# A change to a kernel

A Trainium2 kernel in raw Bass. Each change is traced through the code before it is run; then its result is given, and at the end why.

## The inputs

From the reference program:

~~~python
kernel_name = 'mk_perceiver_d2_seqx_r2_3d34b5'
~~~

The reference program's inputs, by name, type and shape:

~~~text
x: float32 [8, 64, 512]
ctx_1024: float32 [8, 1601, 512]
L0_xattn_q_w: float32 [512, 512]
L0_xattn_q_b: float32 [512]
L0_xattn_k_w: float32 [512, 512]
L0_xattn_k_b: float32 [512]
L0_xattn_v_w: float32 [512, 512]
L0_xattn_v_b: float32 [512]
L0_xattn_o_w: float32 [512, 512]
L0_xattn_o_b: float32 [512]
L0_attn_Wq: float32 [512, 1024]
L0_attn_Wk: float32 [512, 1024]
L0_attn_Wv: float32 [512, 1024]
L0_attn_Wo: float32 [1024, 512]
L0_attn_bo: float32 [512]
L0_ffn_w_gate: float32 [1408, 512]
L0_ffn_w_up: float32 [1408, 512]
L0_ffn_w_down: float32 [512, 1408]
L1_xattn_Wq: float32 [512, 512]
L1_xattn_bq: float32 [512]
L1_xattn_Wk: float32 [512, 512]
L1_xattn_bk: float32 [512]
L1_xattn_Wv: float32 [512, 512]
L1_xattn_bv: float32 [512]
L1_xattn_Wo: float32 [512, 512]
L1_xattn_bo: float32 [512]
L1_xattn_rel_k_table: float32 [65, 32]
L1_xattn_rel_v_table: float32 [65, 32]
L1_attn_ln1_g: float32 [512]
L1_attn_ln1_b: float32 [512]
L1_attn_ln2_g: float32 [512]
L1_attn_ln2_b: float32 [512]
L1_attn_time_decay: float32 [512]
L1_attn_time_first: float32 [512]
L1_attn_time_mix_k: float32 [512]
L1_attn_time_mix_v: float32 [512]
L1_attn_time_mix_r: float32 [512]
L1_attn_att_Wk: float32 [512, 512]
L1_attn_att_Wv: float32 [512, 512]
L1_attn_att_Wr: float32 [512, 512]
L1_attn_att_Wo: float32 [512, 512]
L1_attn_cm_k: float32 [512]
L1_attn_cm_r: float32 [512]
L1_attn_ffn_Wk: float32 [2048, 512]
L1_attn_ffn_Wr: float32 [512, 512]
L1_attn_ffn_Wv: float32 [512, 2048]
L1_ffn_Win: float32 [512, 64]
L1_ffn_bin_: float32 [64]
L1_ffn_W1: float32 [64, 16]
L1_ffn_b1: float32 [64, 16]
L1_ffn_W2: float32 [64, 16]
L1_ffn_b2: float32 [64]
L1_ffn_Wout: float32 [64, 512]
L1_ffn_bout: float32 [512]
~~~

## The kernel

This version passes the check below. Parts that the changes do not touch are left out, as marked.

~~~python
from contextlib import ExitStack
import numpy as np
import concourse.bass as bass
from concourse import mybir
from concourse.alu_op_type import AluOpType as ALU
ACT = mybir.ActivationFunctionType
AX = mybir.AxisListType
F32 = mybir.dt.float32
F32R = mybir.dt.float32r
U32 = mybir.dt.uint32
P = 128
B, SQ, D = 8, 64, 512
SK = 1601
TOK = B * SQ
NT = TOK // P
KC = D // P
# ... lines 17 to 21 left out
HID = 4 * D
HC = HID // P
# ... lines 24 to 26 left out
    def __init__(self, eng, sem, base=0):
        self.eng, self.sem, self.n, self.base = eng, sem, 0, base
# ... lines 29 to 36 left out
class Region:
    def __init__(self, nc, at):
        self.nc, self.at, self.placed = nc, -(-at // 32) * 32, {}
    def tensor(self, name, shape, dt=F32):
        t = self.nc.alloc_sbuf_tensor_at(name, shape, dt, offset=self.at)
        self.placed[name] = (self.at, shape)
        self.at += -(-4 * int(np.prod(shape[1:])) // 32) * 32
        return t
    def rounded(self, name):
        at, shape = self.placed[name]
        return self.nc.alloc_sbuf_tensor_at(name + "_r", shape, F32R, offset=at)
# ... lines 48 to 67 left out
    def vector(self, dve, ch, src, dst):
        for t in range(NT):
            self.moments(ch, t, src)
        for t in range(NT):
            self.apply(dve, t, src, dst)
# ... lines 73 to 78 left out
    def tensor(self, pe, t, bank, src, ident):
        pe.wait_ge(self.tile_ready, t + 1)
        for c in range(KC):
            last = self.nc.tensor.transpose(bank[:, c * P:(c + 1) * P], src[:, t, c * P:(c + 1) * P], ident)
        last.then_inc(self.transposed, 1)
# ... lines 84 to 86 left out
def linear_to_tokens(nc, bank, xt, t, w, n0, n1, chunks=KC):
    for c in range(chunks):
        last = nc.tensor.matmul(bank[:, 0:n1 - n0], xt[:, c, t * P:(t + 1) * P], w[:, c, n0:n1],
                                start=(c == 0), stop=(c == chunks - 1))
    return last
def linear_to_features(nc, bank, w, g, xt, chunks=KC):
# ... lines 93 to 95 left out
def local_projections(nc, sem, s):
    with ExitStack() as ctx:
# ... lines 98 to 106 left out
        kv_ps, kv_out, q_ps, q_out = sem("kv_ps"), sem("kv_out"), sem("q_ps"), sem("q_out")
# ... lines 108 to 110 left out
        bank = s.bank
# ... lines 112 to 211 left out
def small_attention(nc, sem, s, name, dh, scale, mask, w_out, out_bias, prefetch, at, nm, pt_at=None, beside=None):
    with ExitStack() as ctx:
# ... lines 214 to 224 left out
        s_ps, s_free, shifted, exped, p_ready = (sem(name + n) for n in ("s_ps", "s_free", "shifted", "exped", "p_ready"))
        pt_ps, pt_out, o_ps, o_out, y_ps, x_done = (sem(name + n) for n in ("pt_ps", "pt_out", "o_ps", "o_out", "y_ps", "x_done"))
        xb_ready, dv = sem(name + "xb_ready"), sem(name + "dve_step")
        bank = s.bank
# ... lines 229 to 353 left out
def split_product(nc, bank, parts, chunks=KC):
    (w_hi, w_lo), (x_hi, x_lo) = parts
# ... lines 356 to 361 left out
def self_projections(nc, sem, s, nm):
    with ExitStack() as ctx:
        bq_zero = sem("bq1_zero")
        names = "k_ps k_out q_ps q_out v_ps v_out xt_hi xt_lo k_hi k_lo q_hi q_lo v_hi v_lo"
        S = {n: sem("b3_" + n) for n in names.split()}
        bank = s.bank
# ... lines 368 to 405 left out
        def _(act):
            def rounded(n, g):
                nc.scalar.copy(hi[n][:, :, group(g)], whole[n][:, :, group(g)]).then_inc(S[n + "_hi"], 1)
# ... lines 409 to 461 left out
        self.divided, self.rounded, self.done = (sem(name + "_" + n) for n in ("divided", "rounded", "done"))
# ... lines 463 to 498 left out
    def vector(self, dve, ch, count):
        for n in range(self.started, min(self.started + count, self.CHUNKS)):
            if n % (self.CHUNKS // 2) == 0:
                dve.wait_ge(self.s.loaded["wg" if n == 0 else "wu"], 16)
            self.fp4.divide(dve, ch, n, self.chunk(n))
            self.started = n + 1
            for k in range(self.CHUNKS):
                if k >= self.BY_POOL and (k + 2 == n or (n == self.CHUNKS - 1 and k + 2 > n)):
                    self.fp4.join(dve, self.nc.vector, k, self.chunk(k))
# ... lines 508 to 512 left out
def fp4_layer(nc, sem, s, nm, after):
# ... lines 514 to 531 left out
    bank = s.bank
# ... lines 533 to 539 left out
    flat = lambda w: w[:].rearrange("p r n -> p (r n)")
# ... lines 541 to 562 left out
    with nc.Block() as block:
# ... lines 564 to 632 left out
        def _(pe):
# ... lines 634 to 641 left out
            for kind, k in ORDER:
# ... lines 643 to 645 left out
                elif kind == "gu":
# ... lines 647 to 651 left out
                    linear_to_tokens(nc, bank(2 + k % 2), s.XT, t, wgT, a, b).then_inc(g_ps, 1)
                    linear_to_tokens(nc, bank(4 + k % 2), s.XT, t, wuT, a, b).then_inc(u_ps, 1)
                else:
# ... lines 655 to 657 left out
                    linear_to_tokens(nc, bank(6 + k % 2), hT, k, wdT, 0, D, IC).then_inc(y_ps, 1)
# ... lines 659 to 688 left out
VISITS_OF = [range(p * NCH, (p + 1) * NCH) for p in range(B + 1)]
UNITS = [[u for q in VISITS_OF[p] for u in units_of_visit(q)] for p in range(B + 1)]
ORDER = [u for units in UNITS for u in units]
NUMBER = {u: n for n, u in enumerate(ORDER)}
def on_dve(unit):
    kind, q, b, c, j = unit
    return kind == "k" and (c == 0 or (b == B - 1 and c == 1))
# ... lines 696 to 700 left out
def period(p):
    slots = 2 * len(UNITS[p])
    at = [[] for _ in range(slots + 8)]
    put = lambda slot, item: at[min(slot, slots + 7)].append(item)
    if p == B - 1:
        turns, lag, scored, spread = (lambda j: 16 + j // 2), 1, (21, 22, 24, 25, 27, 28, slots, slots), 31
    elif p == B:
# ... lines 708 to 710 left out
    if p >= 1:
        for kt in range(P_GROUPS):
            put(max(turns(2 * kt + 1) + lag, 2 * kt + 4 if p == B else 0), ("p", kt))
# ... lines 714 to 721 left out
        out += sorted(at[slot], key=lambda item: "ptrs".index(item[0]))
        if slot < slots:
            out.append(("u", slot))
    if p >= 1:
# ... lines 726 to 732 stand in the diff
    m = Region(nc, s.after_base)
    wv_hi, wv_lo = m.tensor("wv_hi", [P, KC, D], F32R), m.tensor("wv_lo", [P, KC, D], F32R)
    ctx_raw = [m.tensor(f"ctx_raw{r}", [P, KC, (FIRST_EVEN, CH)[r]]) for r in range(2)]
    ctx_hi = [m.tensor(f"ctx_hi{r}", [P, KC, (FIRST_EVEN, CH)[r]], F32R) for r in range(2)]
    ctx_lo = [m.rounded(f"ctx_raw{r}") for r in range(2)]
    K = [m.tensor(f"K{r}", [P, KC, (FIRST_EVEN, CH, CH)[r]]) for r in range(3)]
# ... lines 739 to 749 stand in the diff
    sel = m.tensor("sel", [PAIRS, OCT, P])
    relk, relv = m.tensor("relk", [P, SKEW]), m.tensor("relv", [EDGE, 2 * DH])
    kbias = m.tensor("kbias", [P, KC])
    one = m.tensor("one", [P, 1])
# ... lines 754 to 758 left out
    t6 = Region(nc, s.b6_free)
    rel_out = [t6.tensor(f"rel_out{r}", [P, OCT, 4, SKEW]) for r in range(2)]
    tv_last, bq = t6.tensor("tv_last", [P, DH]), t6.tensor("bq", [P, KC])
    zeros = t6.tensor("zeros", [P, PAIRS * SQ])
    assert s.late_end <= e_at <= s.b6_at and t6.at <= e_at + 4 * PAIRS * SK
    wk = Region(nc, s.xn_at)
# ... lines 765 to 774 stand in the diff
    o_all = bank(BANK_O)[:, 0:KC * SQ]
    def wait_copied(eng, unit):
        if unit[0] == "v":
            eng.wait_ge(S["v_out"], V_NTH[unit])
        elif on_dve(unit):
# ... lines 780 to 788 left out
    def wait_k_free(eng, b, c):
        if c == NCH - 1:
            eng.wait_ge(S["s_ps"], len(S_JOBS) * b + 4)
        elif b >= 1:
            eng.wait_ge(S["s_ps"], len(S_JOBS) * (b - 1) + (2, 8, 6)[c])
    def load_ctx(sp, q):
        b, c, _ = VISITS[q]
        r = q % 2
        if q >= 2:
            wait_projected(sp, q - 2)
# ... lines 799 to 804 stand in the diff
        sp.wait_ge(rel_stored[b % 2], 16 * (b // 2 + 1))
        for p in range(PAIRS):
            at = rel_scr[b, p]
            skewed = bass.AP(at.tensor, at.offset + SQ - 1, [[SQ * SKEW, 2], [SKEW - 1, SQ], [1, EDGE]])
            sp.dma_start(corr[:, p, :], skewed).then_inc(corr_loaded, 16)
    def exchange_near(sp, b):
        for o in range(OCT):
            sp.wait_ge(S["exped"], PAIRS * b + 4 * o + 4)
            if b >= 1 and o == 0:
                sp.wait_ge(S["near_loaded"], 16 * PAIRS * b)
            sp.dma_start(p_scr[4 * o:4 * o + 4, :, SQ:SKEW].rearrange("a p k -> p a k"),
                         E[:, 4 * o:4 * o + 4, 0:EDGE]).then_inc(S["e_stored"], 16)
        sp.wait_ge(S["e_stored"], 32 * (b + 1))
        if b >= 1:
            sp.wait_ge(S["t_ps"], T_GROUPS * b)
        for p in range(PAIRS):
            at = p_scr[p]
            skewed = bass.AP(at.tensor, at.offset + 1, [[SQ * SKEW, 2], [SKEW + 1, SQ], [1, EDGE]])
            sp.dma_start(near[:, p, :], skewed).then_inc(S["near_loaded"], 16)
    with nc.Block() as block:
        @block.sync
        def _(sp):
            load_ctx(sp, 0)
            load_ctx(sp, 1)
            sp.dma_start(bq[:], s.dram["b3q"]).then_inc(S["l_small"], 16)
            sp.dma_start(kbias[:], s.dram["b3k"]).then_inc(S["l_small"], 16)
            sp.dma_start(vbias[:], s.dram["b3v"].partition_broadcast(P)).then_inc(S["l_small"], 16)
            sp.dma_start(relk[:], s.dram["relk"]).then_inc(S["l_small"], 16)
            sp.dma_start(relv[:], s.dram["relv"]).then_inc(S["l_small"], 16)
            sp.dma_start(tv_last[:], s.dram["relv_last"].partition_broadcast(P)).then_inc(S["l_small"], 16)
            sp.dma_start(sel[:], s.dram["sel"]).then_inc(S["l_small"], 16)
# ... lines 836 to 853 stand in the diff
                        load_corr(sp, p + 1)
            for q in range(len(VISITS) - 2, len(VISITS)):
                wait_projected(sp, q)
            for n in ("w3o", "b3o", "vecs", "awk", "awv", "awr", "awo", "fwr"):
                src = s.dram[n].partition_broadcast(P) if n == "b3o" else s.dram[n]
                sp.dma_start(s.late[n][:], src).then_inc(s.loaded[n], 16)
        @block.gpsimd
        def _(pool):
            nc.gpsimd.memset(one[:], 1.0).then_inc(S["one_set"], 1)
            nc.gpsimd.memset(zeros[:], 0.0).then_inc(S["zeroed"], 1)
            pool.wait_ge(S["one_set"], 1)
            for q in range(len(VISITS)):
# ... lines 866 to 869 left out
                nc.gpsimd.tensor_tensor(ctx_hi[r][:, :, 0:n], ctx_raw[r][:, :, 0:n],
                                        one[:].unsqueeze(1).broadcast_to([P, KC, n]), ALU.mult).then_inc(S["split_hi"], 1)
                pool.wait_ge(S["split_hi"], q + 1)
                nc.gpsimd.tensor_tensor(ctx_lo[r][:, :, 0:n], ctx_raw[r][:, :, 0:n], ctx_hi[r][:, :, 0:n].bitcast(F32),
                                        ALU.subtract).then_inc(S["split_lo"], 1)
        @block.tensor
        def _(pe):
# ... lines 877 to 882 left out
            def half_unit(unit, second):
                kind, q, b, c, j = unit
                n, r = NUMBER[unit], q % 2
                dst = bank(4 + n % 2)
                if not second:
# ... lines 888 to 892 left out
                    if q == 0:
                        pe.wait_ge(S["v_lo"], 1)
                        if kind == "k":
                            pe.wait_ge(S["k_lo"], KC)
# ... lines 897 to 908 left out
                if second:
                    last.then_inc(S[kind + "_ps"], 1)
# ... lines 911 to 924 left out
            def scores(b, job):
# ... lines 926 to 930 left out
                if b == 0 and job == 0:
                    pe.wait_ge(S["rel_out_act"], 2 * B)
                    pe.wait_ge(S["rel_out_dve"], 2 * B)
                else:
                    pe.wait_ge(S["s_out"], 4 * (b * len(S_JOBS) + job))
# ... lines 936 to 940 left out
                last.then_inc(S["s_ps"], 1)
            def turn(b, j):
                last_batch = b == B - 1
                dst = bank((BANK_T, 0, 1)[j % 3] if last_batch else BANK_T)
                if j == 0:
                    pe.wait_ge(S["r_out"], 2 * b)
                    if last_batch:
                        pe.wait_ge(S["s_out"], 4 * B * len(S_JOBS))
                else:
                    pe.wait_ge(S["et_out"], T_GROUPS * b + max(j - 2 if last_batch else j, 0))
                kt, o = divmod(j, 2)
                if kt < KT_TILES:
                    k0, n = keys_of_tile(kt)
                    pe.wait_ge(S["exped"], PAIRS * b + 4 * o + 4)
                    src = lambda p: E[:, p, k0:k0 + n]
                else:
                    n = EDGE
                    pe.wait_ge(S["near_loaded"], 16 * PAIRS * (b + 1))
                    src = lambda p: near[:, p, :]
                for r in range(4):
                    last = nc.tensor.transpose(dst[0:n, r * P:(r + 1) * P], src(4 * o + r), s.ident[:])
                last.then_inc(S["t_ps"], 1)
            def weigh(b, kt):
                pe.wait_ge(S["et_out"], T_GROUPS * b + 2 * kt + 2)
                if kt == 0:
                    pe.wait_ge(S["normed"], b)
# ... lines 967 to 979 left out
                last.then_inc(S["pv_done"], 1)
            def spread_inverse(b, step):
                if step == 0:
                    pe.wait_ge(S["et_out"], T_GROUPS * (b + 1))
                    pe.wait_ge(S["inverted"], b + 1)
                    last = nc.tensor.transpose(bank(BANK_T)[0:PAIRS, 0:P], inverse[:], s.ident[:])
                else:
                    pe.wait_ge(S["r_out"], 2 * b + 1)
# ... lines 988 to 990 left out
                last.then_inc(S["r_ps"], 1)
            for p, ba, items in PERIODS:
                for kind, k in items:
                    if kind == "u":
                        half_unit(UNITS[p][k // 2], k % 2)
                        if p == 0 and k % 2 and k // 2 < B:
                            relative(k // 2)
                    elif kind == "s":
                        scores(p, k)
                    elif kind == "t":
                        turn(ba, k)
                    elif kind == "p":
                        weigh(ba, k)
                    elif kind == "r":
                        spread_inverse(ba, k)
        @block.scalar
        def _(act):
# ... lines 1008 to 1015 left out
            for g in range(KC):
                nc.scalar.copy(wk_hi[:, g], raw_k[:, g]).then_inc(S["k_hi"], 1)
# ... lines 1018 to 1025 left out
            def relative_copy(b):
# ... lines 1027 to 1029 left out
                for r in range(2):
                    nc.scalar.copy(rel_out[b % 2][:, :, r, :],
                                   bank(r)[:, 0:OCT * SKEW].rearrange("p (o k) -> p o k", o=OCT)).then_inc(S["rel_out_act"], 1)
            def turned(b, j):
                kt = j // 2
                n = EDGE if kt == KT_TILES else keys_of_tile(kt)[1]
                src = bank((BANK_T, 0, 1)[j % 3] if b == B - 1 else BANK_T)
# ... lines 1037 to 1042 stand in the diff
                if b >= 1:
                    act.wait_ge(S["inverted"], b)
                for p in range(PAIRS):
                    nc.scalar.activation(E[:, p, :], E[:, p, :], ACT.Exp, scale=scale, bias=peak[:, p:p + 1],
                                         accum_out=total[:, p:p + 1]).then_inc(S["exped"], 1)
            def inverse_copy(b, step):
                act.wait_ge(S["r_ps"], 2 * b + step + 1)
                if step == 0:
                    nc.scalar.copy(inverse_rows[:], bank(BANK_T)[0:PAIRS, 0:P]).then_inc(S["r_out"], 1)
                else:
# ... lines 1053 to 1060 stand in the diff
                            k_copy(unit)
                        if p == 0 and k // 2 < B:
                            relative_copy(k // 2)
                    elif kind == "t":
                        turned(ba, k)
                    elif kind == "s" and k == len(S_JOBS) - 1:
                        exponentials(p)
                    elif kind == "r":
                        inverse_copy(ba, k)
        @block.vector
        def _(dve):
# ... lines 1072 to 1076 left out
            v.tensor_tensor(wv_lo[:], raw_v[:], wv_hi[:].bitcast(F32), ALU.subtract).then_inc(S["v_lo"], 1)
# ... lines 1078 to 1082 left out
            ch.add(v.tensor_tensor(relk[:, 0:SKEW - 1], relk[:, 0:SKEW - 1],
                                   relk[:, SKEW - 1:SKEW].broadcast_to([P, SKEW - 1]), ALU.subtract))
            ch.link(v.tensor_tensor(relv[:].rearrange("p (h d) -> p h d", h=2), relv[:].rearrange("p (h d) -> p h d", h=2),
                                    over(tv_last[0:EDGE, 0:DH], 1, 2), ALU.subtract))
            dve.wait_ge(S["bias_ready"], KC)
            v.memset(relk[:, SKEW - 1:SKEW], 0.0).then_inc(S["relk_ready"], 1)
            for g in range(KC):
                dve.wait_ge(S["k_hi"], g + 1)
                v.tensor_tensor(wk_lo[:, g], raw_k[:, g], wk_hi[:, g].bitcast(F32), ALU.subtract).then_inc(S["k_lo"], 1)
# ... lines 1092 to 1098 left out
            def v_copy(unit):
# ... lines 1100 to 1102 left out
                if at >= V_RING:
                    ob, okt = divmod(at - V_RING, KT_TILES)
                    dve.wait_ge(S["pv_done"], ob * P_GROUPS + okt + 1)
# ... lines 1106 to 1114 left out
            def score_copies(b, job):
                c, o = S_JOBS[job]
                k0, n = keys_of_chunk(c)
                dve.wait_ge(S["s_ps"], b * len(S_JOBS) + job + 1)
                if b >= 1:
                    dve.wait_ge(S["t_ps"], T_GROUPS * (b - 1) + 2 * (tiles_of_chunk(c)[-1] + 1))
                if c == 0:
                    dve.wait_ge(corr_loaded, 16 * PAIRS * (b + 1))
                    dve.wait_ge(S["e_stored"], 32 * b)
                    first = s.PS[:, 0:4, 0:EDGE]
                    v.tensor_tensor(first, first, corr[:, 4 * o:4 * o + 4, :], ALU.add).then_inc(S["corrected"], 1)
                    dve.wait_ge(S["corrected"], OCT * b + o + 1)
                if b == 0 and job == 0:
                    for r in range(2):
                        dve.wait_ge(rel_stored[r], 16 * (B // 2))
                    dve.wait_ge(S["p_zeroed"], 16)
                    dve.wait_ge(S["k_lo"], KC)
                    dve.wait_ge(S["q_out"], KC)
                for r in range(4):
                    p = 4 * o + r
                    v.tensor_scalar(E[:, p, k0:k0 + n], bank(r)[:, 0:n], 1.0, None, ALU.mult, ALU.max,
                                    accum_out=tops[:, p, c:c + 1]).then_inc(S["s_out"], 1)
                if job == len(S_JOBS) - 1:
                    dve.wait_ge(S["s_out"], 4 * (b + 1) * len(S_JOBS))
                    ch.link(v.tensor_reduce(peak[:], tops[:], AX.X, ALU.max))
                    v.tensor_scalar(peak[:], peak[:], -scale, None, ALU.mult).then_inc(S["peaked"], 1)
            def invert(b):
                dve.wait_ge(S["exped"], PAIRS * (b + 1))
                if b >= 1:
                    dve.wait_ge(S["r_ps"], 2 * b - 1)
                v.reciprocal(inverse[:], total[:]).then_inc(S["inverted"], 1)
# ... lines 1146 to 1155 stand in the diff
                            v_copy(unit)
                        elif on_dve(unit):
                            k_copy(unit)
                        if p == 0 and k // 2 < B:
                            relative_copy(k // 2)
                    elif kind == "s":
                        score_copies(p, k)
                    elif kind == "t" and k == 6:
                        invert(ba)
                    elif kind == "norm":
                        normalise(ba)
def late_weights(nc, s):
    m = Region(nc, s.after_base)
    s.x0, s.vecs, s.fwr = m.tensor("x0", [P, NT, D]), m.tensor("vecs", [P, len(VECS), KC]), m.tensor("fwr", [P, KC, D])
    s.after_x0 = m.at
    s.aw = {n: m.tensor(n, [P, KC, D]) for n in ("awk", "awv", "awr", "awo")}
    s.after_aw = m.at
    s.w3o, s.b3o = m.tensor("w3o", [P, KC, D]), m.tensor("b3o", [P, D])
    s.late = {"w3o": s.w3o, "b3o": s.b3o, "vecs": s.vecs, "fwr": s.fwr, **s.aw}
    s.late_end = m.at
# ... lines 1176 to 1181 stand in the diff
    y_ps, x_done, xb = (sem("b8_" + n) for n in ("y_ps", "x_done", "xb"))
    bank = s.bank
# ... lines 1184 to 1190 stand in the diff
            for t in range(NT):
                linear_to_tokens(nc, bank(4 + t), s.YT, t, wo, 0, D).then_inc(y_ps, 1)
        @block.gpsimd
        def _(pool):
            pool.wait_ge(s.loaded["b3o"], 16)
# ... lines 1196 to 1218 left out
VECS = ("ln1_g", "ln1_b", "mix_k", "mix_v", "mix_r", "first", "decay", "ln2_g", "ln2_b", "cm_k", "cm_r")
# ... lines 1220 to 1222 left out
class Turned:
    def __init__(self, nc, sem, s, name, vec, gain, bias):
        self.nc, self.s, self.gain, self.bias = nc, s, vec(gain), vec(bias)
        self.turned, self.ready, self.diff = (sem(name + n) for n in ("turned", "ready", "diff"))
    def tensor(self, pe, nm):
        s = self.s
        pe.wait_ge(nm.tile_ready, NT)
        for c in range(KC):
            for t in range(NT):
                last = self.nc.tensor.transpose(s.bank(c)[:, t * P:(t + 1) * P], s.XN[:, t, c * P:(c + 1) * P], s.ident[:])
            last.then_inc(self.turned, 1)
    def scalar(self, act, xa):
        for c in range(KC):
            act.wait_ge(self.turned, c + 1)
            self.nc.scalar.activation(xa[:, c, :, 1:], self.s.bank(c).rearrange("p (b q) -> p b q", b=B), ACT.Identity,
                                      bias=self.bias[:, c:c + 1], scale=self.gain[:, c:c + 1]).then_inc(self.ready, 1)
    def pool(self, pool, xa, diff):
        self.nc.gpsimd.memset(xa[:, :, :, 0:1], 0.0).then_inc(self.diff, 1)
        pool.wait_ge(self.diff, 1)
        for c in range(KC):
            pool.wait_ge(self.ready, c + 1)
            self.nc.gpsimd.tensor_tensor(diff[:, c], xa[:, c, :, 1:], xa[:, c, :, 0:SQ], ALU.subtract).then_inc(self.diff, 1)
    def vector(self, dve, xa, diff, mixes, mixed):
        for mix, out in mixes:
            for c in range(KC):
                dve.wait_ge(self.diff, c + 2)
                self.nc.vector.scalar_tensor_tensor(out[:, c], diff[:, c], mix[:, c:c + 1], xa[:, c, :, 0:SQ],
                                                    ALU.mult, ALU.add).then_inc(mixed, 1)
def time_mix(nc, sem, s, nm, after):
    m = Region(nc, s.after_aw)
    vec = lambda n: s.vecs[:, VECS.index(n), :]
# ... lines 1254 to 1256 left out
    xa, diff = padded("xa"), batched("diff")
    xk, xv, xr = batched("xk"), batched("xv"), batched("xr")
    kp, vp, gate, top, fade = padded("kp"), padded("vp"), batched("gate"), padded("top"), padded("fade")
# ... lines 1260 to 1267 left out
    tr = Turned(nc, sem, s, "b9_", vec, "ln1_g", "ln1_b")
    names = ("mixed k_ps v_ps r_ps k_in v_in gate_in pads dve_step decay_exp top_done a_dve a_pool "
             "exps num_pool out_done gated y_ps x_done").split()
    S = {n: sem("b9_" + n) for n in names}
    bank = s.bank
    row = lambda ap: ap.rearrange("p b q -> p (b q)")
    with nc.Block() as block:
        @block.tensor
        def _(pe):
# ... lines 1277 to 1287 left out
            for t in range(NT):
                pe.wait_ge(S["v_in"], KC)
                linear_to_tokens(nc, bank(t), gate[:].rearrange("p c b q -> p c (b q)"), t, w["awo"], 0, D).then_inc(S["y_ps"], 1)
        @block.scalar
        def _(act):
            act.wait_ge(s.loaded["vecs"], 16)
            nc.scalar.activation(wneg[:], vec("decay"), ACT.Exp).then_inc(S["decay_exp"], 1)
            tr.scalar(act, xa)
            split = lambda b: b.rearrange("p (b q) -> p b q", b=B)
            for o in range(KC):
                act.wait_ge(S["k_ps"], o + 1)
                nc.scalar.copy(kp[:, o, :, 1:], split(bank(4 + o))).then_inc(S["k_in"], 1)
            for o in range(KC):
# ... lines 1301 to 1305 left out
                nc.scalar.copy(vp[:, o, :, 1:], split(bank(o))).then_inc(S["v_in"], 1)
            for o in range(KC):
                act.wait_ge(S["r_ps"], o + 1)
                nc.scalar.activation(gate[:, o], split(bank(4 + o)), ACT.Sigmoid).then_inc(S["gate_in"], 1)
        @block.gpsimd
        def _(pool):
# ... lines 1312 to 1314 left out
            for o in range(KC):
                pool.wait_ge(S["top_done"], 2 * o + 2)
                nc.gpsimd.tensor_tensor(p1[:, o], top[:, o, :, 0:SQ], p_now[:, o % 2], ALU.subtract).then_inc(S["a_pool"], 1)
                nc.gpsimd.tensor_tensor(p4[:, o, :, 1:], kp[:, o, :, 1:], top[:, o, :, 1:], ALU.subtract).then_inc(S["a_pool"], 1)
            for o in range(KC):
                pool.wait_ge(S["exps"], 4 * o + 4)
                pool.wait_ge(S["v_in"], o + 1)
                nc.gpsimd.tensor_tensor(row(top[:, o]), row(p4[:, o]), row(vp[:, o]), ALU.mult).then_inc(S["num_pool"], 1)
                nc.gpsimd.tensor_tensor(out_now[:, o, :, 1:], p2[:, o], vp[:, o, :, 1:], ALU.mult).then_inc(S["num_pool"], 1)
            for o in range(KC):
                pool.wait_ge(S["gate_in"], o + 1)
                pool.wait_ge(S["out_done"], o + 1)
                nc.gpsimd.tensor_tensor(gate[:, o], num[:, o], gate[:, o], ALU.mult).then_inc(S["gated"], 1)
# ... lines 1328 to 1330 left out
        def _(dve):
            ch = Chain(dve, S["dve_step"])
            v = nc.vector
            dve.wait_ge(s.loaded["vecs"], 16)
            dve.wait_ge(S["decay_exp"], 1)
            ch.link(v.tensor_scalar(wneg[:], wneg[:], -1.0, None, ALU.mult))
            for o in range(KC):
                ch.add(v.tensor_copy(row(fade[:, o]), wneg[:, o:o + 1].broadcast_to([P, B * PADDED])))
            ch.sync()
            ch.link(v.memset(fade[:, :, :, 0:1], RESET))
            tr.vector(dve, xa, diff, ((vec("mix_k"), xk), (vec("mix_v"), xv), (vec("mix_r"), xr)), S["mixed"])
            dve.wait_ge(S["pads"], 4)
            def exponents(o):
# ... lines 1344 to 1348 left out
                first, past, now = vec("first")[:, o:o + 1], top[:, o, :, 0:SQ], top[:, o, :, 1:]
# ... lines 1350 to 1352 left out
                v.scalar_tensor_tensor(p2[:, o], k, first, p_now[:, o % 2], ALU.add, ALU.subtract).then_inc(S["a_dve"], 1)
                v.scalar_tensor_tensor(p3[:, o, :, 1:], past, wneg[:, o:o + 1], now, ALU.add, ALU.subtract).then_inc(S["a_dve"], 1)
            def sums(o):
                dve.wait_ge(S["exps"], 4 * o + 4)
                dve.wait_ge(S["a_pool"], 2 * (2 + o % 2) + 2)
                ch.link(v.tensor_tensor_scan(row(sum_1[:, o]), row(p3[:, o]), row(p4[:, o]), 0.0, ALU.mult, ALU.add))
                ch.add(v.tensor_tensor(den[:, o % 2], p1[:, o], sum_1[:, o, :, 0:SQ], ALU.mult))
                dve.wait_ge(S["num_pool"], 2 * o + 2)
                ch.link(v.tensor_tensor_scan(row(sum_v[:, o]), row(p3[:, o]), row(top[:, o]), 0.0, ALU.mult, ALU.add))
                ch.add(v.tensor_tensor(num[:, o], p1[:, o], sum_v[:, o, :, 0:SQ], ALU.mult))
# ... lines 1363 to 1365 left out
                v.tensor_tensor(num[:, o], num[:, o], den[:, o % 2], ALU.mult).then_inc(S["out_done"], 1)
# ... lines 1367 to 1373 left out
                dve.wait_ge(S["x_done"], t + 1)
                after.moments(ch, t, s.x0)
                after.apply(dve, t, s.x0, s.XN)
def channel_mix(nc, sem, s, nm, after):
# ... lines 1378 to 1420 stand in the diff
                after.pool(pool, t)
# ... lines 1422 to 1430 stand in the diff
                for w, x in ((fwk_hi[:], xk_hi[:]), (fwk_hi[:], xk_lo[:]), (fwk_lo[:], xk_hi[:])):
                    for c in range(KC):
# ... lines 1433 to 1444 stand in the diff
                for x, w in ((hidden_hi, fwv_hi[:]), (hidden_hi, fwv_lo[:]), (hidden_lo, fwv_hi[:])):
                    for g in range(HC):
                        last = nc.tensor.matmul(bank(4 + t), x[:, g, t * P:(t + 1) * P], w[:, g, :], start=(k == 0), stop=(k == 3 * HC - 1))
                        k += 1
                last.then_inc(S["kv_ps"], 1)
# ... lines 1450 to 1498 stand in the diff
                    rest_of_hidden(g - 1)
            rest_of_hidden(HC - 1)
            for t in range(NT):
                out = flat(y[:])[:, t]
                dve.wait_ge(S["kv_ps"], t + 1)
                dve.wait_ge(S["gate_in"], t + 1)
                dve.wait_ge(S["x_sum"], t + 1)
                ch.link(v.tensor_tensor(out, bank(4 + t), gate[:, t, :], ALU.mult))
# ... lines 1507 to 1510 left out
def kan_layer(nc, sem, s, nm):
    HALF = KAN_I // 2
    m = Region(nc, s.after_x0)
    win, wout, bout = s.kan["win"], s.kan["wout"], s.kan["bout"]
    kan = s.kan["kan"]
    loaded = s.loaded["kan"]
    w1, b1, w2 = kan[:, 0:HALF], kan[:, HALF:2 * HALF], kan[:, 2 * HALF:3 * HALF]
    unit, inner, acc = m.tensor("unit", [P, TOK]), m.tensor("inner", [P, 3, TOK]), m.tensor("acc", [P, TOK])
    S = {n: sem("b11_" + n) for n in "u_ps unit inner acc xb y_ps x_done stored".split()}
    bank = s.bank
    with nc.Block() as block:
        @block.sync
        def _(sp):
            for t in range(NT):
                sp.wait_ge(S["x_done"], t + 1)
                sp.dma_start(s.out[:, t, :], s.X[:, t, :]).then_inc(S["stored"], 16)
            sp.wait_ge(S["stored"], 16 * NT)
        @block.gpsimd
        def _(pool):
            pool.wait_ge(loaded, 64)
# ... lines 1531 to 1533 left out
        def _(pe):
# ... lines 1535 to 1537 left out
            pe.wait_ge(loaded, 64)
# ... lines 1539 to 1554 left out
        def _(dve):
            for i in range(HALF):
                dve.wait_ge(S["inner"], i + 1)
                if i == 0:
                    nc.vector.tensor_scalar(acc[:], inner[:, 0, :], w2[:, 0:1], kan[:, 3 * HALF + 1:3 * HALF + 2],
                                            ALU.mult, ALU.add).then_inc(S["acc"], 1)
                else:
                    dve.wait_ge(S["acc"], i)
                    nc.vector.scalar_tensor_tensor(acc[:], inner[:, i % 3, :], w2[:, i:i + 1], acc[:], ALU.mult, ALU.add).then_inc(S["acc"], 1)
# ... lines 1564 to 1569 left out
def perceiver_kernel(nc, dram, out):
    s = Shared()
    s.dram, s.out = dram, out
    with ExitStack() as kept:
        sem = lambda name: kept.enter_context(nc.semaphore(name))
        s.PS = kept.enter_context(nc.psum_tensor("PS", [P, 8, D], F32))
        s.bank = lambda i: s.PS[:, i, :]
# ... lines 1577 to 1584 left out
        s.w, s.loaded = {}, {}
# ... lines 1586 to 1671 left out
def kernel(**inputs):
# ... lines 1673 to 1676 left out
    dram = {n: nc.dram_tensor("in_" + n, a.shape, mybir.dt.from_np(a.dtype), kind="ExternalInput").ap()
# ... lines 1678 to 1682 left out
~~~

## The check

Each version is built for the chip and then run in the instruction-level simulator with its race detector on. The run must end, and the outputs must be finite and agree with the reference within bounds. A version can fail by a data race, a semaphore race, a deadlock, NaN or inf, wrong values, a read of memory that it has not written, or a refusal by the build. The simulator fills memory that was never written with NaN and refuses most reads of bytes that still belong to an earlier tile. The race detector takes semaphore waits and drains, with what follows from them, as order. Queue order serves between TensorE's matmuls and transposes, except in the row-tile case below; on another engine it does not order a compute instruction's write after an earlier compute instruction's read, whatever the distance. It also counts as data races, when nothing orders them, two engines on one PSUM bank and 32-partition quadrant, reads included; two matmuls from different row tiles of one tiling mode into one bank and quadrant; and two Pool instructions in which different Q7 cores both read or both write the same 16 partitions, the cores being counted from each operand's start partition. A wait on an engine's compute instruction covers its earlier compute instructions. Most reads of SBUF or PSUM bytes last written under another tensor's name are refused, padding included.

## Change 1, to the kernel above

~~~diff
--- before.py
+++ after.py
@@ -726,7 +726,10 @@
         out += [("norm", 0)]
     return out
 PERIODS = [(p, p - 1, period(p)) for p in range(B + 1)]
+PIECES, PIECE_RING = 2 * HC, 4
+PIECES_AFTER = [range(i * PIECES // len(UNITS[0]), (i + 1) * PIECES // len(UNITS[0])) for i in range(len(UNITS[0]))]
 def cross_attention(nc, sem, s, nm):
+    s.split_scr = nc.dram_tensor("split_scr", [2, PIECES, P, D], F32, kind="Internal").ap()
     rel_scr = nc.dram_tensor("rel_scr", [B, PAIRS, P, SKEW], F32, kind="Internal").ap()
     p_scr = nc.dram_tensor("p_scr", [PAIRS, P, SKEW], F32, kind="Internal").ap()
     bank = s.bank
@@ -739,11 +742,16 @@
     K.append(K[1])
     e_at = m.at
     E = m.tensor("E", [P, PAIRS, SK])
+    et_at = m.at
     ET = m.tensor("ET", [P, ET_RING, D])
     corr = m.tensor("corr", [P, PAIRS, EDGE])
     near = m.tensor("near", [P, PAIRS, EDGE])
     qT = m.tensor("qT", [P, KC, TOK])
+    yt_at = m.at
     s.YT = m.tensor("YT", [P, KC, TOK])
+    over_et, over_yt = Region(nc, et_at), Region(nc, yt_at)
+    piece_raw = over_et.tensor("piece_raw", [P, PIECE_RING, D])
+    piece_lo, piece_hi = over_et.rounded("piece_raw"), over_yt.tensor("piece_hi", [P, PIECE_RING, D], F32R)
     vbias = m.tensor("vbias", [P, D])
     spread = m.tensor("spread", [P, OCT * P])
     inverse, inverse_rows = m.tensor("inverse", [P, PAIRS]), m.tensor("inverse_rows", [PAIRS, P])
@@ -765,10 +773,12 @@
     wk_hi, wk_lo = wk.tensor("wk_hi", [P, KC, D], F32R), wk.tensor("wk_lo", [P, KC, D], F32R)
     names = ("l_small zeroed p_zeroed one_set q_ps q_out v_hi v_lo k_hi k_lo dve_step bias_ready relk_ready "
              "split_hi split_lo k_ps v_ps k_out_act k_out_dve v_out rel_ps rel_out_act rel_out_dve "
-             "s_ps corrected s_out peaked exped t_ps et_out pv_done r_ps r_out inverted normed e_stored near_loaded").split()
+             "s_ps corrected s_out peaked exped t_ps et_out pv_done r_ps r_out inverted normed piece_hi piece_lo e_stored near_loaded").split()
     S = {n: sem("x_" + n) for n in names}
     ctx_loaded = [sem(f"x_ctx_loaded{r}") for r in range(2)]
     corr_loaded = sem("x_corr_loaded")
+    piece_loaded = [sem(f"x_piece_loaded{r}") for r in range(PIECE_RING)]
+    piece_stored = [sem(f"x_piece_stored{r}") for r in range(PIECE_RING)]
     rel_stored = [sem(f"x_rel_stored{r}") for r in range(2)]
     scale = DH ** -0.5
     BANK_T, BANK_O = 6, 7
@@ -799,6 +809,20 @@
         src = s.dram["ctx_first"][b] if c == 0 else s.dram["ctx"][b, c - 1]
         n = FIRST_EVEN if c == 0 else CH
         sp.dma_start(ctx_raw[r][:, :, 0:n], src).then_inc(ctx_loaded[r], 16)
+    def load_piece(sp, i):
+        r = i % PIECE_RING
+        if i >= PIECE_RING:
+            sp.wait_ge(piece_stored[r], 32 * (i // PIECE_RING))
+        src = s.dram["fwk"][:, i].rearrange("p c n -> p (c n)") if i < HC else s.dram["fwv"][:, i - HC]
+        sp.dma_start(piece_raw[:, r, :], src).then_inc(piece_loaded[r], 16)
+    def store_piece(sp, i):
+        r = i % PIECE_RING
+        sp.wait_ge(S["piece_hi"], i + 1)
+        sp.dma_start(s.split_scr[0, i], piece_hi[:, r, :].bitcast(F32)).then_inc(piece_stored[r], 16)
+        sp.wait_ge(S["piece_lo"], i + 1)
+        sp.dma_start(s.split_scr[1, i], piece_lo[:, r, :].bitcast(F32)).then_inc(piece_stored[r], 16)
+        if i + PIECE_RING < PIECES:
+            load_piece(sp, i + PIECE_RING)
     def load_corr(sp, b):
         if b >= 1:
             sp.wait_ge(S["corrected"], OCT * b)
@@ -836,18 +860,31 @@
             sp.wait_ge(S["zeroed"], 1)
             sp.dma_start(p_scr[:, :, 0:SQ].rearrange("a p k -> p a k"),
                          zeros[:].rearrange("p (a k) -> p a k", k=SQ)).then_inc(S["p_zeroed"], 16)
+            for i in range(PIECE_RING):
+                load_piece(sp, i)
             for b in range(B):
                 sp.wait_ge(S["rel_out_act"], 2 * (b + 1))
                 sp.wait_ge(S["rel_out_dve"], 2 * (b + 1))
                 sp.dma_start(rel_scr[b].rearrange("a p k -> p a k"),
                              rel_out[b % 2][:].rearrange("p o r k -> p (o r) k")).then_inc(rel_stored[b % 2], 16)
+                for i in PIECES_AFTER[b]:
+                    store_piece(sp, i)
             load_corr(sp, 0)
             sp.wait_ge(S["p_zeroed"], 16)
+            stored = PIECES_AFTER[B - 1][-1] + 1
             for p, ba, items in PERIODS:
                 for c in range(NCH):
                     q = p * NCH + c
                     if 2 <= q:
                         load_ctx(sp, q)
+                    if p == 0 and c >= 2:
+                        for i in range(stored, stored + 7):
+                            store_piece(sp, i)
+                        stored += 7
+                    if p == 1 and c < 2:
+                        for i in range(stored, (stored + PIECES) // 2 if c == 0 else PIECES):
+                            store_piece(sp, i)
+                        stored = (stored + PIECES) // 2
                     if ba >= 0 and c == {B - 1: 3, B: 2}.get(p, 1):
                         exchange_near(sp, ba)
                     if c == 3 and p + 1 < B:
@@ -1037,6 +1074,9 @@
                 act.wait_ge(S["t_ps"], T_GROUPS * b + j + 1)
                 if b * P_GROUPS + kt >= 2:
                     act.wait_ge(S["pv_done"], b * P_GROUPS + kt - 1)
+                elif j == 0:
+                    for r in range(PIECE_RING):
+                        act.wait_ge(piece_stored[r], 32 * (PIECES // PIECE_RING))
                 nc.scalar.copy(ET[0:n, j % ET_RING, :], src[0:n, :]).then_inc(S["et_out"], 1)
             def exponentials(b):
                 act.wait_ge(S["peaked"], b + 1)
@@ -1053,8 +1093,15 @@
                     if b >= 1:
                         act.wait_ge(S["normed"], b)
                     nc.scalar.copy(spread[:], bank(BANK_T)[:, 0:OCT * P]).then_inc(S["r_out"], 1)
+            def piece_round(i):
+                r = i % PIECE_RING
+                act.wait_ge(piece_loaded[r], 16 * (i // PIECE_RING + 1))
+                nc.scalar.copy(piece_hi[:, r, :], piece_raw[:, r, :]).then_inc(S["piece_hi"], 1)
             for p, ba, items in PERIODS:
                 for kind, k in items:
+                    if p == 0 and kind == "u" and k % 2:
+                        for i in PIECES_AFTER[k // 2]:
+                            piece_round(i)
                     if kind == "u" and k % 2:
                         unit = UNITS[p][k // 2]
                         if unit[0] == "k" and not on_dve(unit):
@@ -1146,10 +1193,21 @@
             def normalise(b):
                 dve.wait_ge(S["r_out"], 2 * (b + 1))
                 dve.wait_ge(S["pv_done"], P_GROUPS * (b + 1))
+                if b == 0:
+                    for r in range(PIECE_RING):
+                        dve.wait_ge(piece_stored[r], 32 * (PIECES // PIECE_RING))
                 v.tensor_tensor(s.YT[:, :, b * SQ:(b + 1) * SQ], o_all.rearrange("p (g q) -> p g q", g=KC),
                                 spread[:].rearrange("p (g q) -> p g q", g=KC), ALU.mult).then_inc(S["normed"], 1)
+            def piece_rest(i):
+                r = i % PIECE_RING
+                dve.wait_ge(S["piece_hi"], i + 1)
+                v.tensor_tensor(piece_lo[:, r, :], piece_raw[:, r, :], piece_hi[:, r, :].bitcast(F32),
+                                ALU.subtract).then_inc(S["piece_lo"], 1)
             for p, ba, items in PERIODS:
                 for kind, k in items:
+                    if p == 0 and kind == "u" and k % 2:
+                        for i in PIECES_AFTER[k // 2]:
+                            piece_rest(i)
                     if kind == "u" and k % 2:
                         unit = UNITS[p][k // 2]
                         if unit[0] == "v":
@@ -1176,6 +1234,7 @@
     s.b8 = Region(nc, nc.sbuf_usable_end // 32 * 32 - 4 * HC * KC * P)
     s.fwk_at = s.b8.at
     s.fwk = s.b8.tensor("fwk", [P, HC, KC, P])
+    s.fwk_lo = s.b8.rounded("fwk")
 def cross_output(nc, sem, s, nm, nm2):
     wo, bo = s.w3o, s.b3o
     dv = sem("b8_dve_step")
@@ -1184,7 +1243,8 @@
     with nc.Block() as block:
         @block.sync
         def _(sp):
-            sp.dma_start(s.fwk[:], s.dram["fwk"]).then_inc(s.loaded["fwk"], 16)
+            sp.dma_start(s.fwk_lo[:].bitcast(F32).rearrange("p g c n -> p g (c n)"),
+                         s.split_scr[1, 0:HC].rearrange("g p n -> p g n")).then_inc(s.loaded["fwk"], 16)
         @block.tensor
         def _(pe):
             pe.wait_ge(s.loaded["w3o"], 16)
@@ -1378,43 +1438,42 @@
     m = Region(nc, s.after_x0)
     vec = lambda n: s.vecs[:, VECS.index(n), :]
     fwk = s.fwk
-    fwk_lo, fwk_hi = s.b8.rounded("fwk"), m.tensor("fwk_hi", [P, HC, KC, P], F32R)
+    fwk_lo, fwk_hi = s.fwk_lo, m.tensor("fwk_hi", [P, HC, KC, P], F32R)
     grouped = lambda x: x.rearrange("p g c n -> p g (c n)")
     hidden, hidden_lo = grouped(fwk[:]), grouped(fwk_lo[:])
     hidden_hi = grouped(fwk_hi[:])
     fwv, fwv_hi = m.tensor("fwv", [P, HC, D]), m.tensor("fwv_hi", [P, HC, D], F32R)
     fwv_lo = m.rounded("fwv")
+    GROUP = HC // 4
     xa, diff = m.tensor("xa2", [P, KC, B, PADDED]), m.tensor("diff2", [P, KC, B, SQ])
     xr, gate = m.tensor("xr2", [P, KC, B, SQ]), m.tensor("gate2", [P, NT, D])
     over = Region(nc, s.xn_at)
     xk, xk_hi = over.tensor("xk2", [P, KC, B, SQ]), over.tensor("xk2_hi", [P, KC, B, SQ], F32R)
     xk_lo = over.rounded("xk2")
-    y, one = xr, m.tensor("one2", [P, 1])
+    y = xr
     s.kan = {n: m.tensor(n, shape) for n, shape in (("win", [P, KC, P]), ("wout", [P, D]), ("kan", [P, 3 * KAN_I // 2 + 2]), ("bout", [P, D]))}
     assert m.at <= s.fwk_at, m.at - s.fwk_at
     tr = Turned(nc, sem, s, "b10_", vec, "ln2_g", "ln2_b")
-    S = {n: sem("b10_" + n) for n in ("l_v mixed k_hi k_lo x_hi x_lo h_ps relu squared h_hi h_lo one v_split r_ps gate_in kv_ps "
+    S = {n: sem("b10_" + n) for n in ("mixed mixed_r x_hi x_lo h_ps relu squared h_hi h_lo r_ps gate_in kv_ps "
                                       "x_sum x_done dve_step").split()}
+    l_k, l_v_hi, l_v_lo = [sem(f"b10_l_k{j}") for j in range(4)], sem("b10_l_v_hi"), sem("b10_l_v_lo")
     bank = s.bank
     flat = lambda x: x.rearrange("p c b q -> p c (b q)")
     AHEAD = 4
     with nc.Block() as block:
         @block.sync
         def _(sp):
-            sp.dma_start(fwv[:], s.dram["fwv"]).then_inc(S["l_v"], 16)
+            for j in range(4):
+                gs = slice(j * GROUP, (j + 1) * GROUP)
+                sp.dma_start(hidden_hi[:, gs].bitcast(F32), s.split_scr[0, gs].rearrange("g p n -> p g n")).then_inc(l_k[j], 16)
+            sp.dma_start(fwv_hi[:].bitcast(F32), s.split_scr[0, HC:PIECES].rearrange("g p n -> p g n")).then_inc(l_v_hi, 16)
+            sp.dma_start(fwv_lo[:].bitcast(F32), s.split_scr[1, HC:PIECES].rearrange("g p n -> p g n")).then_inc(l_v_lo, 16)
             for n, t in s.kan.items():
                 src = s.dram[n].partition_broadcast(P) if n == "bout" else s.dram[n]
                 sp.dma_start(t[:], src).then_inc(s.loaded["kan"], 16)
         @block.gpsimd
         def _(pool):
-            nc.gpsimd.memset(one[:], 1.0).then_inc(S["one"], 1)
             tr.pool(pool, xa, diff)
-            pool.wait_ge(S["one"], 1)
-            pool.wait_ge(S["l_v"], 16)
-            for g in range(HC):
-                nc.gpsimd.tensor_tensor(fwv_hi[:, g], fwv[:, g], one[:].broadcast_to([P, D]), ALU.mult).then_inc(S["v_split"], 1)
-                pool.wait_ge(S["v_split"], 2 * g + 1)
-                nc.gpsimd.tensor_tensor(fwv_lo[:, g], fwv[:, g], fwv_hi[:, g].bitcast(F32), ALU.subtract).then_inc(S["v_split"], 1)
             for t in range(NT):
                 nc.gpsimd.tensor_tensor(s.X[:, t, :], s.X[:, t, :], s.x0[:, t, :], ALU.add).then_inc(S["x_sum"], 1)
             for t in range(NT):
@@ -1422,9 +1481,15 @@
         @block.tensor
         def _(pe):
             tr.tensor(pe, nm)
+            pe.wait_ge(s.loaded["fwr"], 16)
+            pe.wait_ge(S["mixed_r"], KC)
+            pe.wait_ge(tr.ready, KC)
+            for t in range(NT):
+                linear_to_tokens(nc, bank(t), flat(xr[:]), t, s.fwr, 0, D).then_inc(S["r_ps"], 1)
+            pe.wait_ge(s.loaded["fwk"], 16)
             pe.wait_ge(S["x_lo"], KC)
             for g in range(HC):
-                pe.wait_ge(S["k_lo"], g + 1)
+                pe.wait_ge(l_k[g // GROUP], 16)
                 if g >= 4:
                     pe.wait_ge(S["relu"], g - 3)
                 k = 0
@@ -1433,12 +1498,8 @@
                         last = nc.tensor.matmul(bank(4 + g % 4), w[:, g, c, :], flat(x)[:, c], start=(k == 0), stop=(k == 3 * KC - 1))
                         k += 1
                 last.then_inc(S["h_ps"], 1)
-            pe.wait_ge(s.loaded["fwr"], 16)
-            pe.wait_ge(S["mixed"], 2 * KC)
-            pe.wait_ge(tr.ready, KC)
-            for t in range(NT):
-                linear_to_tokens(nc, bank(t), flat(xr[:]), t, s.fwr, 0, D).then_inc(S["r_ps"], 1)
-            pe.wait_ge(S["v_split"], 2 * HC)
+            pe.wait_ge(l_v_hi, 16)
+            pe.wait_ge(l_v_lo, 16)
             pe.wait_ge(S["h_lo"], HC)
             for t in range(NT):
                 k = 0
@@ -1450,49 +1511,35 @@
         @block.scalar
         def _(act):
             tr.scalar(act, xa)
-            act.wait_ge(s.loaded["fwk"], 16)
-            def key_weights(g):
-                nc.scalar.copy(fwk_hi[:, g], fwk[:, g]).then_inc(S["k_hi"], 1)
             def round_hidden(g):
                 act.wait_ge(S["squared"], g + 1)
                 nc.scalar.copy(hidden_hi[:, g], hidden[:, g]).then_inc(S["h_hi"], 1)
-            for g in range(AHEAD):
-                key_weights(g)
             for c in range(KC):
                 act.wait_ge(S["mixed"], c + 1)
                 nc.scalar.copy(xk_hi[:, c], xk[:, c]).then_inc(S["x_hi"], 1)
+            for t in range(NT):
+                act.wait_ge(S["r_ps"], t + 1)
+                nc.scalar.activation(gate[:, t, :], bank(t), ACT.Sigmoid).then_inc(S["gate_in"], 1)
             for g in range(HC):
-                if g + AHEAD < HC:
-                    key_weights(g + AHEAD)
                 act.wait_ge(S["h_ps"], g + 1)
                 nc.scalar.activation(hidden[:, g], bank(4 + g % 4), ACT.Relu).then_inc(S["relu"], 1)
                 if g >= 1:
                     round_hidden(g - 1)
             round_hidden(HC - 1)
-            for t in range(NT):
-                act.wait_ge(S["r_ps"], t + 1)
-                nc.scalar.activation(gate[:, t, :], bank(t), ACT.Sigmoid).then_inc(S["gate_in"], 1)
         @block.vector
         def _(dve):
             ch = Chain(dve, S["dve_step"])
             v = nc.vector
-            def key_weights(g):
-                dve.wait_ge(S["k_hi"], g + 1)
-                v.tensor_tensor(fwk_lo[:, g], fwk[:, g], fwk_hi[:, g].bitcast(F32), ALU.subtract).then_inc(S["k_lo"], 1)
             def rest_of_hidden(g):
                 dve.wait_ge(S["h_hi"], g + 1)
                 v.tensor_tensor(hidden_lo[:, g], hidden[:, g], hidden_hi[:, g].bitcast(F32), ALU.subtract).then_inc(S["h_lo"], 1)
             dve.wait_ge(tr.turned, KC)
+            tr.vector(dve, xa, diff, ((vec("cm_r"), xr),), S["mixed_r"])
             tr.vector(dve, xa, diff, ((vec("cm_k"), xk),), S["mixed"])
-            for g in range(AHEAD):
-                key_weights(g)
             for c in range(KC):
                 dve.wait_ge(S["x_hi"], c + 1)
                 v.tensor_tensor(xk_lo[:, c], xk[:, c], xk_hi[:, c].bitcast(F32), ALU.subtract).then_inc(S["x_lo"], 1)
-            tr.vector(dve, xa, diff, ((vec("cm_r"), xr),), S["mixed"])
             for g in range(HC):
-                if g + AHEAD < HC:
-                    key_weights(g + AHEAD)
                 dve.wait_ge(S["relu"], g + 1)
                 v.tensor_tensor(hidden[:, g], hidden[:, g], hidden[:, g], ALU.mult).then_inc(S["squared"], 1)
                 if g >= 1:
~~~

### Trace

1. Inventory.
- Constants: `PIECES` = 2*16 = 32, `PIECE_RING` = 4, `PIECES_AFTER`, and DRAM `split_scr` [2, 32, 128, 512].
- `piece_raw`/`piece_lo` lie over ET and `piece_hi` over YT. There are two new counters and eight ring semaphores.
- `load_piece`/`store_piece` run on SP, inside the rel loop and periods 0 and 1, with the first four loads ahead of that loop.
- ACT gets `piece_round` and a wait before the first ET write. DVE gets `piece_rest` and a wait before the first YT write.
- `fwk_lo` is made in `late_weights` and loaded from `split_scr[1, 0:16]` in `cross_output`.
- `channel_mix`: on-chip weight splits are replaced by four `l_k` loads, `l_v_hi` and `l_v_lo`. The gate product moves first, and `mixed_r` is new.

2. Space. `piece_raw` takes 4*512*4 = 8192 bytes. The `ET_RING` line is left out, but ET is released two key tiles later (`pv_done` of kt-1, two j per tile), which fits a ring of 4, so ET is 8192 bytes too. `piece_hi` is 8192 bytes, exactly YT's 4*512*4. Neither overlay moves `m.at`. Is another tensor alive there in period 0? `qT` sits between the two overlays and is untouched. The startup tensors of `t6` end at or below `e_at + 4*PAIRS*SK` by the assert, the end of E. In `channel_mix` the region shrinks by `one2`.

3. Ring data, slot 0. Load 0 raises `piece_loaded[0]` to 16. ACT waits 16*(0//4+1) = 16 and writes `piece_hi`. DVE waits `piece_hi` >= 1, reads raw and hi, and writes `piece_lo` in place. SP stores hi, waits `piece_lo` >= 1, and stores lo. Load 4 waits `piece_stored[0]` >= 32, both stores. This orders the new raw write after both engine reads, since the lo store followed DVE, which followed ACT. ACT's next `piece_hi` write waits for load 4, hence the old hi store and DVE read. Last trip, i=31: slot 3, load threshold 32*7 = 224, final total 256. Two DMAs share a semaphore, but every wait asks for all increments then issued, so no partial mix meets it.

4. Names and types. Raw is written by DMA as `piece_raw`, lo by DVE as `piece_raw_r`, hi by ACT as `piece_hi`; each reader uses the same name. The DMAs bitcast F32R to F32. The Trainium skill's "DMA: Bandwidth & Descriptors" says a float32r destination always casts and casts need GpSimd; here both sides are float32, so SP copies are legal. Bytes reaching the float32r matmuls were already rounded by ACT or DVE. Whether the builder accepts a DMA as their producer is not printed.

5. Indices. `units_of_visit` is left out, but 1601 keys make 13 tiles in four chunks. Four k units per chunk plus 13 v units suggest 29 units. `PIECES_AFTER[0]` = {0}, [7] = {7}, [9] = {9,10}, [19] = {20,21}, [28] = {30,31}. SP therefore starts its second part with `stored` = 8: stores 8..14 at p=0 c=2, 15..21 at c=3, 22..26 at p=1 c=0 and 27..31 at c=1. All 32 occur once.

6. Rel loop: can it stall? At unit 4 ACT needs piece 4, loaded by `store_piece(0)` in SP's b=0 trip. That trip needs `rel_out` 2 from both engines, produced at unit 0. Trip b=7 loads piece 11, rounded at unit 10. Piece 12, at unit 11, needs store 8, behind `load_ctx(2)`. That waits for visit 0's projections, units 0 to 7 on this count, already passed. No cycle.

7. Period 0. Store 14 at c=2 needs ACT and DVE at unit 13, before that unit's copy; units through 12 belong to visit 1, whose context was loaded first. Stores 15..21 at c=3 need unit 19, inside visit 2, loaded at c=2. Then `load_corr(sp, 1)` waits `corrected` >= 2. Loaded pieces reach 25, so engines can run through unit 23. The fourth chunk reuses K[1], and its copies wait `s_ps` >= 4. PE cannot refill unit 22's bank for unit 24 before that copy, and its job 2 needs DVE's job 1. Both corrections therefore precede the piece wall at unit 24.

8. Tightest point: p=1 c=1. `load_ctx(5)` waits for visit 3, units 22..28, before store 27, which alone loads piece 31. ACT and DVE wait for piece 31 before copying unit 28. Does unit 28's projection need that copy? PE's bank is `4 + n % 2`, so unit 28 needs unit 26 copied. `out` places score items before ("u", slot), and both engines stall only at the odd slot of unit 28, having finished all earlier items. PE finishes unit 28, `load_ctx(5)` proceeds, store 27 loads 31, and the stall ends. Piece 30 came from store 26 at c=0.

9. Handover. ACT before ET at b=0, j=0 waits `piece_stored[r]` >= 32*8 = 256 for all four. SP reaches store 31 before `exchange_near(0)` and waits for nothing from period 1, so this finishes. DVE waits likewise before YT's b=0 columns. Later writes follow those waits. `weigh` needs transposed rows that ACT writes, and YT is filled over eight batches.

10. DRAM read-back. Is `split_scr` landed before the next block reads it? ACT and DVE waited for every store, and the reads begin in a later `nc.Block`. `split_scr[0, g]` holds rounded group g and [1, g] its rest; `g p n -> p g n` matches the grouped layout. Indices 16..31 are fwv.

11. Channel mix, order. DVE produces `mixed_r`, then `mixed`. PE waits `mixed_r` >= 4, reads xr and writes banks 0..3 after `tr.ready` >= 4, so ACT's reads of those banks are over. ACT rounds xk, then takes `r_ps` 1..4 while PE uses banks 4..7. DVE needs only `x_hi`, incremented before ACT's gate waits. No cycle.

12. Channel mix, buffers. For g=0, 7 and 15 PE waits `l_k[0]`, `l_k[1]` and `l_k[3]`, each with its own semaphore, plus `loaded["fwk"]` for lo. Relu overwrites fwk group g only after `h_ps` g+1, which follows PE's read of lo; `hidden_hi` overwrites later still. Value products wait for both v loads and `h_lo` 16. `y = xr`: y chunk 0 overwrites data used by all four gate products, and `gate_in` 1 covers only one. `kv_ps` >= 1 comes from later PE work, and the skill's TensorE page says matmuls complete in program order. That closes it.

13. Removed waits. `l_v`, `k_hi`, `k_lo`, `one` and `v_split` lose producers and consumers together. Pool's addition to X now runs earlier, but DVE's result still waits `x_sum`. The semaphore count grows by 10 in attention and 2 here (19 to 21); the total against the skill's 256 cannot be formed from printed lines.

14. Weighing. No fault follows from the printed code. The riskiest access is piece 31's load behind `load_ctx(5)`, closed by PE needing only unit 26's copy (`4 + n % 2`). Remaining risk is the unseen semaphore total and build handling of DMA-fed float32r operands. The forecast is a pass.

Verdict before the run: it passes the check (chance of passing: 80 in 100).

### Result

The version passed the check. It also gave the right result on a Trainium2 chip.

## Why change 1 passed

A near version read memory that it had not written, or went out of bounds:

~~~text
RuntimeError: Attempt to read data for sbuf tensor fwk_r_14303 (id: 154) accessed memory that's potentially conflicting with
  - fwk_2178 (line 41, 
~~~

From that version to this one:

~~~diff
--- before.py
+++ after.py
@@ -1235,4 +1235,5 @@
     s.fwk_at = s.b8.at
     s.fwk = s.b8.tensor("fwk", [P, HC, KC, P])
+    s.fwk_lo = s.b8.rounded("fwk")
 def cross_output(nc, sem, s, nm, nm2):
     wo, bo = s.w3o, s.b3o
@@ -1243,5 +1244,5 @@
         @block.sync
         def _(sp):
-            sp.dma_start(s.fwk[:].rearrange("p g c n -> p g (c n)"),
+            sp.dma_start(s.fwk_lo[:].bitcast(F32).rearrange("p g c n -> p g (c n)"),
                          s.split_scr[1, 0:HC].rearrange("g p n -> p g n")).then_inc(s.loaded["fwk"], 16)
         @block.tensor
@@ -1438,5 +1439,5 @@
     vec = lambda n: s.vecs[:, VECS.index(n), :]
     fwk = s.fwk
-    fwk_lo, fwk_hi = s.b8.rounded("fwk"), m.tensor("fwk_hi", [P, HC, KC, P], F32R)
+    fwk_lo, fwk_hi = s.fwk_lo, m.tensor("fwk_hi", [P, HC, KC, P], F32R)
     grouped = lambda x: x.rearrange("p g c n -> p g (c n)")
     hidden, hidden_lo = grouped(fwk[:]), grouped(fwk_lo[:])
@@ -1467,5 +1468,5 @@
                 sp.dma_start(hidden_hi[:, gs].bitcast(F32), s.split_scr[0, gs].rearrange("g p n -> p g n")).then_inc(l_k[j], 16)
             sp.dma_start(fwv_hi[:].bitcast(F32), s.split_scr[0, HC:PIECES].rearrange("g p n -> p g n")).then_inc(l_v_hi, 16)
-            sp.dma_start(fwv[:], s.split_scr[1, HC:PIECES].rearrange("g p n -> p g n")).then_inc(l_v_lo, 16)
+            sp.dma_start(fwv_lo[:].bitcast(F32), s.split_scr[1, HC:PIECES].rearrange("g p n -> p g n")).then_inc(l_v_lo, 16)
             for n, t in s.kan.items():
                 src = s.dram[n].partition_broadcast(P) if n == "bout" else s.dram[n]
~~~

The easiest place to break is the name under which the low key weights arrive. On-chip, `fwk_lo` used to be written by DVE, so reads by the matmuls matched. After the change a DMA fills those bytes. The line that keeps it right is `sp.dma_start(s.fwk_lo[:].bitcast(F32)...`, with `s.fwk_lo = s.b8.rounded("fwk")` created early enough for `cross_output`, and `fwk_lo, fwk_hi = s.fwk_lo, ...` reusing that same tensor in `channel_mix`.

The near version loaded through `s.fwk[:]`. Its message reports a read of `fwk_r_14303` over bytes of `fwk_2178`. The reader is likely the matmul with `fwk_lo[:]` as weights. The rule is the check's own: most reads of bytes last written under another tensor's name are refused. The same mismatch stood in `sp.dma_start(fwv[:], ...)`, cured by `fwv_lo[:].bitcast(F32)`; no run shows that one alone failing (not run).

The later reuse is safe too: Relu writes `hidden` under the `fwk` name before ACT and DVE read it, and DVE rewrites `hidden_lo`, which is `fwk_lo`, before the value products read it. The ring is held by `piece_stored[r]` waits at 32 per round, and 256 before ET or YT is written.

The trace in hindsight. The forecast was right. Step 4 came nearest to the deciding rule, but traced names only for the pieces. Step 12 checked the order of the `fwk_lo` and value loads and not the name each is written under, so the riskiest line was left to the inventory in step 1. Recounted and holding: 32 pieces, each stored once; ring total 256; ten and two extra semaphores. Steps 5 to 8 rest on a unit count of 29 with `units_of_visit` left out, and step 2 on an unseen `ET_RING`. The pass settles the doubts of steps 4 and 13 for the build: in this kernel the float32r operands fed by DMA from `split_scr` are accepted and the semaphores suffice. The chip's right result supports the values as well.

To carry over. When an on-chip producer of an aliased tensor is replaced by a DMA, check that the DMA writes through the same tensor name that the first reader uses, for every aliased pair the change touches.
